# Completion semaphores for the transposed-activation loads of the later batches in a fused attention and FFN layer

A Trainium2 kernel in raw Bass, reviewed for correctness before it was run.

## The reference

~~~python
import numpy as np
import jax
import jax.numpy as jnp
def _softmax(x, axis=-1):
    return jax.nn.softmax(x, axis=axis)
def _gelu(x):
    return jax.nn.gelu(x, approximate=True)
def _silu(x):
    return jax.nn.silu(x)
def _sigmoid(x):
    return jax.nn.sigmoid(x)
def _layernorm(x, axis=-1, eps=1e-05):
    m = jnp.mean(x, axis=axis, keepdims=True)
    v = jnp.var(x, axis=axis, keepdims=True)
    return (x - m) / jnp.sqrt(v + eps)
def _scatter_add(tgt, idx, src, axis=0):
    return tgt.at[idx].add(src)
def _segment_sum(src, seg, n):
    return jax.ops.segment_sum(src, seg, n)
kernel_name = 'mk_seq_postln_d1_jaxref_r8_e421c1'
def setup_inputs(seed: int=0):
    np.random.seed(seed)
    _w = jnp.asarray
    def _L0_attn_setup():
        import jax, jax.numpy as jnp
        import numpy as np
        NEG_INF = -1e+30
        def rotary_pos_emb(x):
            B, T, H, D = x.shape
            exponents = (jnp.arange(0, D, 2)[:D // 2] // D).astype(jnp.float32)
            freqs = 1.0 / jnp.power(jnp.float32(1000.0), exponents)
            theta = jnp.arange(T, dtype=jnp.float32)[:, None] * freqs[None, :]
            cos = jnp.cos(theta)[None, :, None, :]
            sin = jnp.sin(theta)[None, :, None, :]
            xr = x.astype(jnp.float32).reshape(B, T, H, D // 2, 2)
            x0, x1 = (xr[..., 0], xr[..., 1])
            out = jnp.stack([x0 * cos - x1 * sin, x0 * sin + x1 * cos], axis=-1)
            return out.reshape(B, T, H, D).astype(x.dtype)
        def attention_fwd(x, wq, wk, wv, wo, n_heads=32):
            B, T, C = x.shape
            hd = C // n_heads
            xq = (x @ wq.T).reshape(B, T, n_heads, hd)
            xk = (x @ wk.T).reshape(B, T, n_heads, hd)
            xv = (x @ wv.T).reshape(B, T, n_heads, hd)
            xq = rotary_pos_emb(xq)
            xk = rotary_pos_emb(xk)
            scale = hd ** (-0.5)
            scores = jnp.einsum('bqhd,bkhd->bhqk', xq, xk) * scale
            causal = jnp.tril(jnp.ones((T, T), dtype=bool))
            scores = jnp.where(causal[None, None], scores, NEG_INF)
            probs = jax.nn.softmax(scores.astype(jnp.float32), axis=-1).astype(xq.dtype)
            out = jnp.einsum('bhqk,bkhd->bqhd', probs, xv).reshape(B, T, C)
            return out @ wo.T
        key = jax.random.key(seed)
        ks = jax.random.split(key, 5)
        B, T, C = (2, 256, 512)
        s = 0.02
        return {'x': jax.random.normal(ks[0], (B, T, C), jnp.float32), 'wq': jax.random.normal(ks[1], (C, C), jnp.float32) * s, 'wk': jax.random.normal(ks[2], (C, C), jnp.float32) * s, 'wv': jax.random.normal(ks[3], (C, C), jnp.float32) * s, 'wo': jax.random.normal(ks[4], (C, C), jnp.float32) * s}
    _L0_attn_in = _L0_attn_setup()
    def _L0_ffn_setup():
        import jax, jax.numpy as jnp
        import numpy as np
        HIDDEN = 512
        INTER = 1376
        def _ternary_quantize(w):
            scale = jnp.mean(jnp.abs(w))
            return jnp.clip(jnp.round(w / scale), -1.0, 1.0) * scale
        key = jax.random.key(seed)
        kx, kg, ku, kd = jax.random.split(key, 4)
        x = jax.random.normal(kx, (2, 256, HIDDEN), dtype=jnp.float32)
        w_gate = _ternary_quantize(jax.random.normal(kg, (INTER, HIDDEN), dtype=jnp.float32) * 0.02)
        w_up = _ternary_quantize(jax.random.normal(ku, (INTER, HIDDEN), dtype=jnp.float32) * 0.02)
        w_down = _ternary_quantize(jax.random.normal(kd, (HIDDEN, INTER), dtype=jnp.float32) * 0.02)
        return {'x': x, 'w_gate': w_gate, 'w_up': w_up, 'w_down': w_down}
    _L0_ffn_in = _L0_ffn_setup()
    _d = {'L0_attn_x': _L0_attn_in['x'], 'L0_attn_wq': _L0_attn_in['wq'], 'L0_attn_wk': _L0_attn_in['wk'], 'L0_attn_wv': _L0_attn_in['wv'], 'L0_attn_wo': _L0_attn_in['wo'], 'L0_ffn_w_gate': _L0_ffn_in['w_gate'], 'L0_ffn_w_up': _L0_ffn_in['w_up'], 'L0_ffn_w_down': _L0_ffn_in['w_down']}
    _x0 = _d['L0_attn_x']
    _d['L0_attn_x'] = jax.random.normal(jax.random.fold_in(jax.random.key(seed), 1), (4, 256, 512), dtype=_x0.dtype)
    del _x0
    return _d
def reference(L0_attn_x, L0_attn_wq, L0_attn_wk, L0_attn_wv, L0_attn_wo, L0_ffn_w_gate, L0_ffn_w_up, L0_ffn_w_down):
    def _L0_attn_ref(x, wq, wk, wv, wo):
        import jax, jax.numpy as jnp
        import numpy as np
        NEG_INF = -1e+30
        def rotary_pos_emb(x):
            B, T, H, D = x.shape
            exponents = (jnp.arange(0, D, 2)[:D // 2] // D).astype(jnp.float32)
            freqs = 1.0 / jnp.power(jnp.float32(1000.0), exponents)
            theta = jnp.arange(T, dtype=jnp.float32)[:, None] * freqs[None, :]
            cos = jnp.cos(theta)[None, :, None, :]
            sin = jnp.sin(theta)[None, :, None, :]
            xr = x.astype(jnp.float32).reshape(B, T, H, D // 2, 2)
            x0, x1 = (xr[..., 0], xr[..., 1])
            out = jnp.stack([x0 * cos - x1 * sin, x0 * sin + x1 * cos], axis=-1)
            return out.reshape(B, T, H, D).astype(x.dtype)
        def attention_fwd(x, wq, wk, wv, wo, n_heads=32):
            B, T, C = x.shape
            hd = C // n_heads
            xq = (x @ wq.T).reshape(B, T, n_heads, hd)
            xk = (x @ wk.T).reshape(B, T, n_heads, hd)
            xv = (x @ wv.T).reshape(B, T, n_heads, hd)
            xq = rotary_pos_emb(xq)
            xk = rotary_pos_emb(xk)
            scale = hd ** (-0.5)
            scores = jnp.einsum('bqhd,bkhd->bhqk', xq, xk) * scale
            causal = jnp.tril(jnp.ones((T, T), dtype=bool))
            scores = jnp.where(causal[None, None], scores, NEG_INF)
            probs = jax.nn.softmax(scores.astype(jnp.float32), axis=-1).astype(xq.dtype)
            out = jnp.einsum('bhqk,bkhd->bqhd', probs, xv).reshape(B, T, C)
            return out @ wo.T
        return attention_fwd(x, wq, wk, wv, wo)
    def _L0_ffn_ref(x, w_gate, w_up, w_down):
        import jax, jax.numpy as jnp
        import numpy as np
        HIDDEN = 512
        INTER = 1376
        def _ternary_quantize(w):
            scale = jnp.mean(jnp.abs(w))
            return jnp.clip(jnp.round(w / scale), -1.0, 1.0) * scale
        xf = x.astype(jnp.float32) / 128.0
        gate = jnp.einsum('bsh,ih->bsi', xf, w_gate)
        up = jnp.einsum('bsh,ih->bsi', xf, w_up)
        inter = jax.nn.silu(gate) * up
        inter_q = jnp.trunc(jnp.clip(inter * 128.0, -128.0, 127.0)).astype(jnp.int8)
        down = jnp.einsum('bsi,hi->bsh', inter_q.astype(jnp.float32), w_down)
        out = jnp.trunc(jnp.clip(down * 128.0, -128.0, 127.0)).astype(jnp.int8)
        return out
    x = L0_attn_x
    x = _layernorm(x + _L0_attn_ref(x, L0_attn_wq, L0_attn_wk, L0_attn_wv, L0_attn_wo), axis=-1)
    x = _layernorm(x + _L0_ffn_ref(x, L0_ffn_w_gate, L0_ffn_w_up, L0_ffn_w_down), axis=-1)
    return x
_drawn_inputs = setup_inputs
def setup_inputs(seed=0):
    import zlib
    import numpy as np
    out = dict(_drawn_inputs(seed))
    spreads = {}
    factors = {'L0_attn_wq': 8.0, 'L0_attn_wk': 7.902}
    for name, (base, spread) in spreads.items():
        noise = np.random.default_rng([zlib.crc32(name.encode()), seed]).standard_normal(out[name].shape)
        drawn = base * np.exp(spread * noise) if base else spread * noise
        out[name] = jnp.asarray(drawn.astype(out[name].dtype))
    for name, factor in factors.items():
        out[name] = (out[name] * factor).astype(out[name].dtype)
    return out
~~~

## The kernel before

This version failed with a semaphore race:

~~~text
SemaphoreRace: SP (I-76) increments semaphore 117:s_xt_in from 16 to 32 and is not ordered after Activation (I-545)'s wait for it >= 16, which can be met by SP (I-63) (incremented it to 16) and also by this update: on hardware the wait may pass after either.
~~~

Parts that the change does not touch are left out, as marked.

~~~python
import concourse.bass as bass
from concourse import mybir
from contextlib import ExitStack
F32 = mybir.dt.float32
F32R = mybir.dt.float32r
BF16 = mybir.dt.bfloat16
ALU = mybir.AluOpType
ACT = mybir.ActivationFunctionType
AX = mybir.AxisListType
P = 128
B, T, C, H, D = 4, 256, 512, 32, 16
INTER = 1376
NI = -(-INTER // P)
NT = T // P
NTT = B * NT
NC = C // P
SW = 3 * P
BIG = 1.0e30
SLOT = 8 * D
SROWS = 6 * D
QPAIR = 2
OCT = 8
PAIRS = H // QPAIR
OCTS = H // OCT
NP = B * PAIRS
NO = B * OCTS
NQ = NP // 2
MROWS = SROWS + 2 * OCT
Q_AT = (slice(0, 3), slice(3, 6, 2), slice(4, 5))
K_AT = (slice(2, 5), slice(1, 6, 4), slice(0, 1))
PIECE1, PIECE2 = 2, 5
QUARTER = 0.25
TO_HALVES = 2.0 ** 23 - 512
TO_WHOLES = 1024 - QUARTER
FROM_WHOLES = -(2.0 ** 23 + 512)
EPS = 1e-5
HALF = 512
NHALF = B * T // HALF
K_ID = 0
K_MASK = K_ID + P
K_ROT = K_MASK + P
K_HALF = K_ROT + 4 * NT
NK = K_HALF + 1
LAG_ST, LAG_PV, LAG_M = 7, 10, 5
R_PTS = 8
DENSE = [("proj", m, 0, (0, 1, 4, 5, 0, 1)[m], -1, 0) for m in range(6)]
TURN = []
for b in range(B):
    g = b * PAIRS
    if b + 1 < B:
        DENSE += [("proj", m, b + 1, m % 2, g + 1 + 2 * m, 2) for m in range(6)]
    else:
        DENSE += [("yt", t, 0, t % 2, g + 1 + t, 1) for t in range(4)]
        DENSE += [("gate", 0, 0, 0, g + 5, 2), ("up", 0, 0, 1, g + 7, 2), ("gate", 1, 0, 0, g + 9, 2), ("up", 1, 0, 1, g + 11, 2)]
    if b:
        DENSE += [("outp", 0, b - 1, 0, g + 13, 2), ("outp", 1, b - 1, 1, g + 15, 1)]
    for s in range(PAIRS):
        if (g + s) >= LAG_M and (g + s - LAG_M) % 4 == 0:
            TURN.append(("max", 0, (g + s - LAG_M) // 4, g + s))
        for kind, n, at in (("back", 0, 1), ("back", 1, 2), ("chan", 0, 3), ("back", 2, 9), ("back", 3, 10), ("chan", 1, 11)):
            if b and s == at:
                TURN.append((kind, n, b - 1, g + s))
DENSE += [("yt", 4, 0, 0, NP + 3, 1), ("yt", 5, 0, 1, NP + 4, 1), ("outp", 0, B - 1, 0, NP + 9, 0), ("outp", 1, B - 1, 1, NP + 9, 0),
          ("yt", 6, 0, 0, NP + 9, 0), ("yt", 7, 0, 1, NP + 9, 0)]
TURN += [("max", 0, NO - 1, NP + 1), ("back", 0, B - 1, NP + 1), ("back", 1, B - 1, NP + 2), ("chan", 0, B - 1, NP + 3),
         ("back", 2, B - 1, NP + 9), ("back", 3, B - 1, NP + 9), ("chan", 1, B - 1, NP + 9)]
STEPS = NP + LAG_PV - 1
def chunks(item):
    return NC if item[0] in ("proj", "outp", "gate", "up") else 1
def ended(g):
    return [i for i in DENSE if i[4] >= 0 and i[4] + i[5] - 1 == g]
def turned(g):
    return [i for i in TURN if i[3] == g and i[0] != "max"]
UNITS = [(0, c, 1) for c in range(NC)] + [(w, c, 2) for w in (1, 2, 3) for c in range(0, NC, 2)]
def layer(nc, xT, x, wqkvo, wgu, wd, consts, out):
    ctx = ExitStack()
    with ctx:
        def sb(name, shape, dt, where=ctx):
            return where.enter_context(nc.sbuf_tensor(name, shape, dt))
        K = sb("K", [P, NK], F32)
        ident = K[:, K_ID:K_ID + P]
        Y03 = sb("Y03", [P, 4 * C], F32)
        XH, XR, XL = [None] * 2, [None] * 2, [None] * 2
        with ExitStack() as phy:
            XH[1] = sb("XH1", [P, NC, T], F32R, phy)
            with ExitStack() as phx:
                XR[1] = sb("XR1", [P, NC, T], F32, phx)
            XL[1] = sb("XL1", [P, NC, T], F32R, phy)
        Y47 = sb("Y47", [P, 4 * C], F32)
        mz = sb("mz", [P, 2, 8], F32)
        sz = sb("sz", [P, 2, 6], F32)
        def y_tile(t):
            return (Y03, Y47)[t // 4][:, (t % 4) * C:(t % 4 + 1) * C]
        ph1 = ctx.enter_context(ExitStack())
        WQH = sb("WQH", [P, 3, NC, C], F32R, ph1)
        WQL = sb("WQL", [P, 3, NC, C], F32R, ph1)
        XH[0] = sb("XH0", [P, NC, T], F32R, ph1)
        with ExitStack() as phx:
            XR[0] = sb("XR0", [P, NC, T], F32, phx)
        XL[0] = sb("XL0", [P, NC, T], F32R, ph1)
        T1 = sb("T1", [P, C], F32, ph1)
        RQ = sb("RQ", [P, 4, C], F32, ph1)
        QS = sb("QS", [P, 2, NT, H // 2 * P], BF16, ph1)
        QT = [sb(f"QT{o}", [P, 2, OCT, T], BF16, ph1) for o in range(OCTS)]
        with ExitStack() as ph0:
            w_raw = sb("w_raw", [P, 4, NC, C], F32, ph0)
        PTS = sb("PTS", [P, R_PTS, SW], F32, ph1)
        OT = sb("OT", [P, H // 4, T], F32, ph1)
        ON = sb("ON", [P, NT, C], F32, ph1)
        OH = sb("OH", [P, NC, T], F32R, ph1)
        OL = sb("OL", [P, NC, T], F32R, ph1)
        V = sb("V", [P, 2, NT, H, 32], F32, ph1)
        WOH = sb("WOH", [P, NC, C], F32R, ph1)
        WOL = sb("WOL", [P, NC, C], F32R, ph1)
        RES = sb("RES", [P, NT, C], F32, ph1)
        MT = sb("MT", [P, 2, T], BF16, ph1)
        MP = sb("MP", [P, 2, NT, 2, OCT], BF16, ph1)
        nb = sb("nb", [P, 2, NT, OCT], F32, ph1)
        identb = sb("identb", [P, NT, P], BF16, ph1)
        maskb = sb("maskb", [P, NT, P], BF16, ph1)
        rden = sb("rden", [P, 4, H // 2], F32, ph1)
        mv = sb("mv", [P, NT, 8], F32, ph1)
        st = sb("st", [P, NT, 6], F32, ph1)
        ph1.close()
        with ExitStack() as ph3:
            d_sb = sb("d_sb", [P, 2, C], F32, ph3)
            d_c = sb("d_c", [P, 2, C], F32, ph3)
            d_a = sb("d_a", [P, 2, C], F32, ph3)
            d_s = sb("d_s", [P, 2, C], F32, ph3)
            d_n = sb("d_n", [P, 2, 2, C], F32, ph3)
            z = sb("z", [P, 2, C], F32, ph3)
            o = sb("o", [P, 2, C], F32, ph3)
        NS = 4
        GH = sb("GH", [P, NS, 2 * NC * P], F32R)
        GL = sb("GL", [P, NS, 2 * NC * P], F32R)
        gu_raw = sb("gu_raw", [P, 2, 2 * NC * P], F32)
        YH = [sb("YH0", [P, NC, HALF], F32R)]
        YL = [sb("YL0", [P, NC, HALF], F32R)]
        f_sil = sb("f_sil", [P, 2, HALF], F32)
        f_v = sb("f_v", [P, 4, HALF], F32)
        f_c = sb("f_c", [P, HALF], F32)
        f_a = sb("f_a", [P, HALF], F32)
        f_s = sb("f_s", [P, HALF], F32)
        f_n = sb("f_n", [P, 2, HALF], F32)
        wd_raw = sb("wd_raw", [P, 2, C], F32)
        YH.append(sb("YH1", [P, NC, HALF], F32R))
        YL.append(sb("YL1", [P, NC, HALF], F32R))
        IQ = sb("IQ", [P, NI * B * T], F32R)
        DH = sb("DH", [P, NI, C], F32R)
        DL = sb("DL", [P, NI, C], F32R)
        bank = [ctx.enter_context(nc.psum_tensor(f"bank{i}", [P, 512], F32)) for i in range(4)]
        s_pair = ctx.enter_context(nc.psum_tensor("s_pair", [P, 2, 512], F32))
        st_pair = ctx.enter_context(nc.psum_tensor("st_pair", [P, 2, 512], F32))
        bank += [s_pair[:, 0, :], s_pair[:, 1, :], st_pair[:, 0, :], st_pair[:, 1, :]]
        bAV, bTR = bank[2], bank[3]
        bD, bG, bU = bank[2:4], bank[4:6], bank[6:8]
        names = """w_in0 w_in1 w_in2 w_in3 w_in4 w_in5 w_in6 w_in7 w_in8 w_in9 k_in x_in0 x_in1 x_in2 x_in3 xh0 xl0 xt_in xn_in gu_in0 gu_in1 wd_in0 wd_in1
                   ident mask pads v_init w_hi w_lo v_lo xh xl
                   proj t1 rope hi rest mid lo v_sb stk0 stk1 stk2 stk3 sc mx mp0 mp mt_t mt_c mq0 mq1 stt pr pv ot ob rd on oT oh ol yp
                   res ln_dve ln_var ln_rstd y_out yt yh yl
                   gu_hi gu_lo wd_hi wd_lo g_mm u_mm gu_out sil uv f_clip f_abs f_sgn f_whole iq
                   dn d_out o_clip o_abs o_sgn o_whole o_dve z_var z_rstd z_out stored0 stored1""".split()
        S = {n: ctx.enter_context(nc.semaphore("s_" + n)) for n in names}
        block = ctx.enter_context(nc.Block())
        def wait(eng, name, value):
            if not (isinstance(value, int) and value <= 0):
                eng.wait_ge(S[name], value)
        def slots(n, m, half, at):
            a, t = divmod(m, NT)
            return QS[:, a, t, :].rearrange("p (h k d) -> p h k d", k=8, d=D)[:, :, at, :]
        def rotated(m, half):
            heads = slice(half * (H // 2), (half + 1) * (H // 2))
            return RQ[:, m, :].rearrange("p (h o d) -> p h o d", o=1, d=D)[:, heads, :, :]
        @block.sync
        def _(sp):
            def load_xt(b):
                wait(sp, "proj", (b - 1) * 6)
                sp.dma_start(XR[b % 2][:, :, :], xT[b].rearrange("(c p) t -> p c t", p=P)).then_inc(S["xt_in"], 16)
            def load_xn(b):
                wait(sp, "y_out", b * NT)
                sp.dma_start(RES[:, :, :], x[b].rearrange("(t p) c -> p t c", p=P)).then_inc(S["xn_in"], 16)
            def stacks(k):
                b, o = divmod(k, OCTS)
                sp.wait_ge(S["lo"], b * 8 + (o // 2) * 4 + 4)
                wait(sp, "stt", 4 * (k - OCTS) + 4)
                for a in range(2):
                    for t in range(NT):
                        sp.dma_start_transpose(QT[o][:, a, :, t * P:(t + 1) * P],
                                               QS[:, a, t, (o % 2) * OCT * P:(o % 2 + 1) * OCT * P]).then_inc(S[f"stk{o}"], 16)
            def maxima(g):
                sp.wait_ge(S["mt_c"], g + 1)
                sp.dma_start(QT[g % OCTS][SROWS:MROWS, 0, :, :],
                             MT[0:2 * OCT, g % 2, :].rearrange("p (o t) -> p o t", o=1).broadcast_to((2 * OCT, OCT, T))).then_inc(S[f"mq{g % 2}"], 16)
            def load_gu(i, slot):
                wait(sp, "proj", 6 * B)
                wait(sp, "gu_lo", i - 1)
                sp.dma_start(gu_raw[:, slot, :], wgu[bass.ds(i, 1)].rearrange("o p n -> p (o n)")).then_inc(S[f"gu_in{slot}"], 16)
            def load_wd(i, slot):
                wait(sp, "wd_lo", i - 1)
                sp.dma_start(wd_raw[:, slot, :], wd[bass.ds(i, 1)].rearrange("o p n -> p (o n)")).then_inc(S[f"wd_in{slot}"], 16)
            for c in range(NC):
                sp.dma_start(XR[0][:, c, :], xT[0, c * P:(c + 1) * P]).then_inc(S[f"x_in{c}"], 16)
            for u in range(NC, len(UNITS)):
                w, c, n = UNITS[u]
                sp.dma_start(w_raw[:, w, c:c + n, :], wqkvo[w, c * P:(c + n) * P].rearrange("(c p) n -> p c n", p=P)).then_inc(S[f"w_in{u}"], 16)
                if u == NC + 1:
                    sp.dma_start(K[:, :], consts).then_inc(S["k_in"], 16)
            load_xt(1)
            load_xn(0)
            for k in range(OCTS):
                stacks(k)
                if k == 1:
                    load_xt(2)
            maxima(0)
            for k in range(OCTS, NO):
                maxima(k - 3)
                stacks(k)
                if k == 5:
                    load_xt(3)
                if k == 10:
                    load_xn(1)
                if k == 13:
                    load_gu(0, 0)
                    load_gu(1, 1)
                if k == 14:
                    load_xn(2)
                    load_gu(2, 0)
                if k == 15:
                    load_gu(3, 1)
            maxima(NO - 3)
            for i in range(OCTS):
                sp.wait_ge(S[f"stk{i}"], 64 * B)
            load_wd(0, 0)
            load_wd(1, 1)
            maxima(NO - 2)
            maxima(NO - 1)
            load_xn(B - 1)
            load_gu(4, 0)
            load_gu(5, 1)
            load_wd(2, 0)
            load_wd(3, 1)
            with sp.Fori(NS + 2, NI - 1, 2) as i:
                for u in range(2):
                    load_gu(i + u, u)
                    load_wd(i + u - 2, u)
            load_gu(NI - 1, 0)
            for i in range(NI - 3, NI):
                load_wd(i, i % 2)
            for t in range(NTT):
                sp.wait_ge(S["z_out"], t + 1)
                sp.dma_start(out[t * P:(t + 1) * P, :], o[:, t % 2, :]).then_inc(S[f"stored{t % 2}"], 16)
            for r in range(2):
                sp.wait_ge(S[f"stored{r}"], 16 * NTT // 2)
        @block.gpsimd
        def _(pool):
            for i in range(2):
                nc.gpsimd.memset(V[:, i, :, :, :], 0.0).then_inc(S["v_init"], 1)
                pool.wait_ge(S["v_init"], 2 * i + 1)
                nc.gpsimd.memset(V[:, i, :, :, D:D + 1], 1.0).then_inc(S["v_init"], 1)
            def split_gu(i, raw, slot):
                pool.wait_ge(S["gu_hi"], i + 1)
                nc.gpsimd.tensor_tensor(GL[:, slot, :], gu_raw[:, raw, :], GH[:, slot, :].bitcast(F32), ALU.subtract).then_inc(S["gu_lo"], 1)
            def split_wd(i, slot):
                pool.wait_ge(S["wd_hi"], i + 1)
                at = bass.ds(i, 1)
                nc.gpsimd.tensor_tensor(DL[:, at, :].rearrange("p o n -> p (o n)"), wd_raw[:, slot, :],
                                        DH[:, at, :].rearrange("p o n -> p (o n)").bitcast(F32), ALU.subtract).then_inc(S["wd_lo"], 1)
            def x_lo(n):
                pool.wait_ge(S["xh"], n)
                nc.gpsimd.tensor_tensor(XL[n % 2][:, :, :], XR[n % 2][:, :, :], XH[n % 2][:, :, :].bitcast(F32), ALU.subtract).then_inc(S["xl"], 1)
            def rest(n, half, m):
                pool.wait_ge(S["hi"], n * 8 + half * 4 + m + 1)
                nc.gpsimd.tensor_tensor(rotated(m, half), rotated(m, half), slots(n, m, half, slice(PIECE1, PIECE1 + 1)), ALU.subtract).then_inc(S["rest"], 1)
            def rstd(n, t):
                pool.wait_ge(S["ln_var"], n * NT + t + 1)
                nc.gpsimd.tensor_tensor(mv[:, t, 3:4], mv[:, t, 2:3], K[:, K_HALF:K_HALF + 1], ALU.pow).then_inc(S["ln_rstd"], 1)
            for u in (6, 7):
                pool.wait_ge(S["w_hi"], u + 1)
                c = slice(UNITS[u][1], UNITS[u][1] + 2)
                nc.gpsimd.tensor_tensor(WQL[:, 2, c, :], w_raw[:, 2, c, :], WQH[:, 2, c, :].bitcast(F32), ALU.subtract).then_inc(S["v_lo"], 1)
            for m in range(4):
                rest(0, 0, m)
            x_lo(1)
            for m in range(4):
                rest(0, 1, m)
            for g in range(STEPS):
                b, s = divmod(g, PAIRS)
                if 0 < b < B:
                    for m in {1: [0], 2: [1, 2], 3: [3]}.get(s, []):
                        rest(b, 1, m)
                if b + 1 < B:
                    for m in {9: [0, 1], 10: [2], 11: [3]}.get(s, []):
                        rest(b + 1, 0, m)
                if b + 2 < B and s == 13:
                    x_lo(b + 2)
                if 1 < b <= B and s in (0, 1):
                    rstd(b - 2, s)
                if b == B - 1 and s in (1, 3, 5, 9):
                    i = (1, 3, 5, 9).index(s)
                    split_gu(i, i % 2, i)
            rstd(B - 1, 0)
            rstd(B - 1, 1)
            split_wd(0, 0)
            split_wd(1, 1)
            split_gu(4, 0, 0)
            split_wd(2, 0)
            split_gu(5, 1, 1)
            split_wd(3, 1)
            with pool.Fori(NS, NI - 3, 2) as i:
                for u in range(2):
                    split_gu(i + u + 2, u, u)
                    split_wd(i + u, u)
            split_gu(NI - 1, 0, 0)
            for i in range(NI - 3, NI):
                split_wd(i, i % 2)
            for t in range(NTT):
                pool.wait_ge(S["z_var"], t + 1)
                nc.gpsimd.tensor_tensor(mz[:, t % 2, 3:4], mz[:, t % 2, 2:3], K[:, K_HALF:K_HALF + 1], ALU.pow).then_inc(S["z_rstd"], 1)
        @block.scalar
        def _(act):
            def w_hi(u):
                w, c, n = UNITS[u]
                act.wait_ge(S[f"w_in{u}"], 16)
                nc.scalar.activation(WQH[:, w, c:c + n, :] if w < 3 else WOH[:, c:c + n, :], w_raw[:, w, c:c + n, :], ACT.Copy).then_inc(S["w_hi"], 1)
            def x_hi_first(c):
                act.wait_ge(S[f"x_in{c}"], 16)
                nc.scalar.activation(XH[0][:, c, :], XR[0][:, c, :], ACT.Copy).then_inc(S["xh0"], 1)
            def x_hi(n):
                act.wait_ge(S["xt_in"], n * 16)
                wait(act, "proj", (n - 1) * 6)
                nc.scalar.activation(XH[n % 2][:, :, :], XR[n % 2][:, :, :], ACT.Copy).then_inc(S["xh"], 1)
            def sine(n, m, at):
                a, t = divmod(m, NT)
                act.wait_ge(S["proj"], n * 6 + m + 1)
                wait(act, "rope", n * 4 + m)
                sin = K[:, K_ROT + 4 * t + 2 * a + 1:K_ROT + 4 * t + 2 * a + 2]
                nc.scalar.activation(T1[:, :], bank[at][:, :], ACT.Copy, scale=sin).then_inc(S["t1"], 1)
            def values(n, t, at):
                act.wait_ge(S["proj"], n * 6 + 4 + t + 1)
                wait(act, "pv", (n - 1) * (H // 4))
                act.wait_ge(S["v_init"], 4)
                nc.scalar.activation(V[:, n % 2, t, :, 0:D], bank[at][:, :].rearrange("p (h d) -> p h d", d=D), ACT.Copy).then_inc(S["v_sb"], 1)
            def first_piece(n, half, m):
                act.wait_ge(S["rope"], n * 4 + m + 1)
                for i in range(2):
                    wait(act, f"stk{i}" if half else f"stk{2 + i}", 64 * (n + half))
                at = (Q_AT, K_AT)[m // NT][0]
                nc.scalar.activation(slots(n, m, half, at), rotated(m, half).broadcast_to((P, H // 2, 3, D)), ACT.Copy).then_inc(S["hi"], 1)
            def second_piece(n, half, m):
                act.wait_ge(S["rest"], n * 8 + half * 4 + m + 1)
                at = (Q_AT, K_AT)[m // NT][1]
                nc.scalar.activation(slots(n, m, half, at), rotated(m, half).broadcast_to((P, H // 2, 2, D)), ACT.Copy).then_inc(S["mid"], 1)
            def max_out(g):
                act.wait_ge(S["mt_t"], g + 1)
                wait(act, f"mq{g % 2}", 16 * (g // 2))
                nc.scalar.activation(MT[0:2 * OCT, g % 2, :], bTR[0:2 * OCT, 0:P].bitcast(BF16), ACT.Copy).then_inc(S["mt_c"], 1)
            def exps(p):
                act.wait_ge(S["stt"], p + 1)
                wait(act, "pv", (2 * p - R_PTS) // 4 + 1)
                u = 2 * p % R_PTS
                nc.scalar.activation(PTS[:, u:u + 2, :], st_pair[:, :, 0:SW], ACT.Exp, scale=-1.0).then_inc(S["pr"], 1)
            def pv_out(q):
                act.wait_ge(S["pv"], q + 1)
                n, g = divmod(q, H // 4)
                wait(act, "ob", n * 4 - (NT if g < H // 8 else 0))
                nc.scalar.activation(OT[:, g, :], bAV[:, 0:T], ACT.Copy).then_inc(S["ot"], 1)
            def chan_hi(n, k):
                act.wait_ge(S["oT"], n * 2 + k + 1)
                wait(act, "yp", n * NT)
                nc.scalar.activation(OH[:, 2 * k:2 * k + 2, :], bTR[:, :].rearrange("p (c t) -> p c t", c=2), ACT.Copy).then_inc(S["oh"], 1)
            def y_hi(t, at):
                half, r = divmod(t, NTT // NHALF)
                act.wait_ge(S["yt"], t + 1)
                nc.scalar.activation(YH[half][:, :, r * P:(r + 1) * P], bank[at][:, :].rearrange("p (c t) -> p c t", c=NC), ACT.Copy).then_inc(S["yh"], 1)
            def evacuate(item):
                kind, n, b, at = item[:4]
                if kind == "proj" and n < 4:
                    sine(b, n, at)
                elif kind == "proj":
                    values(b, n - 4, at)
                elif kind == "yt":
                    y_hi(n, at)
                elif kind == "gate":
                    act.wait_ge(S["g_mm"], n + 1)
                    act.wait_ge(S["lo"], 8 * B)
                    nc.scalar.activation(f_sil[:, n, :], bank[at][:, :], ACT.Copy).then_inc(S["gu_out"], 1)
                elif kind == "up":
                    act.wait_ge(S["u_mm"], n + 1)
                    for i in range(OCTS):
                        act.wait_ge(S[f"stk{i}"], 64 * B)
                    nc.scalar.activation(f_v[:, n, :], bank[at][:, :], ACT.Copy).then_inc(S["gu_out"], 1)
            def split_gu(i, raw, slot, used):
                act.wait_ge(S[f"gu_in{raw}"], (i - raw) * 8 + 16)
                wait(act, "u_mm", used)
                nc.scalar.activation(GH[:, slot, :], gu_raw[:, raw, :], ACT.Copy).then_inc(S["gu_hi"], 1)
            def split_wd(i, slot):
                act.wait_ge(S[f"wd_in{slot}"], (i - slot) * 8 + 16)
                nc.scalar.activation(DH[:, bass.ds(i, 1), :].rearrange("p o n -> p (o n)"), wd_raw[:, slot, :], ACT.Copy).then_inc(S["wd_hi"], 1)
            for c in range(NC):
                act.dma_start(w_raw[:, 0, c, :], wqkvo[0, c * P:(c + 1) * P]).then_inc(S[f"w_in{c}"], 16)
            for c in range(NC):
                x_hi_first(c)
                w_hi(c)
            w_hi(4)
            w_hi(5)
            act.wait_ge(S["k_in"], 16)
            for name, dst, at in (("ident", identb, K_ID), ("mask", maskb, K_MASK)):
                twice = K[:, at:at + P].rearrange("p (o k) -> p o k", o=1).broadcast_to((P, NT, P))
                nc.scalar.activation(dst[:, :, :], twice, ACT.Copy).then_inc(S[name], 1)
            for m in range(4):
                sine(0, m, DENSE[m][3])
                w_hi(6 + m)
                first_piece(0, 0, m)
                if m:
                    second_piece(0, 0, m - 1)
            second_piece(0, 0, 3)
            for t in range(NT):
                values(0, t, t)
            x_hi(1)
            for m in range(4):
                first_piece(0, 1, m)
                if m:
                    second_piece(0, 1, m - 1)
            second_piece(0, 1, 3)
            for g in range(STEPS):
                b, s = divmod(g, PAIRS)
                if LAG_M <= g <= NP + 1 and (g - LAG_M) % 4 == 0:
                    max_out((g - LAG_M) // 4)
                if LAG_ST <= g < NP + LAG_ST:
                    exps(g - LAG_ST)
                if g >= LAG_PV and g % 2 == 0:
                    pv_out((g - LAG_PV) // 2)
                if 0 < b < B:
                    for m in {1: [0], 2: [1, 2], 3: [3]}.get(s, []):
                        first_piece(b, 1, m)
                        if m:
                            second_piece(b, 1, m - 1)
                    if s == 3:
                        second_piece(b, 1, 3)
                if b + 1 < B:
                    for m in {9: [0, 1], 10: [2], 11: [3]}.get(s, []):
                        first_piece(b + 1, 0, m)
                        if m:
                            second_piece(b + 1, 0, m - 1)
                    if s == 11:
                        second_piece(b + 1, 0, 3)
                if b + 2 < B and s == 12:
                    x_hi(b + 2)
                for item in turned(g):
                    if item[0] == "chan":
                        chan_hi(item[2], item[1])
                for item in ended(g):
                    evacuate(item)
                if b == B - 1 and s in (0, 2, 4, 8):
                    i = (0, 2, 4, 8).index(s)
                    split_gu(i, i % 2, i, 0)
            def silu(n, slot):
                src = f_sil[:, slot, :] if isinstance(n, int) and n < 2 else bG[slot][:, :]
                act.wait_ge(S["g_mm"], n + 1)
                if isinstance(n, int) and n < 2:
                    act.wait_ge(S["gu_out"], 2 * n + 1)
                elif isinstance(n, int) and n < 4:
                    act.wait_ge(S["uv"], n - 1)
                nc.scalar.activation(f_sil[:, slot, :], src, ACT.Silu, scale=1.0 / 128).then_inc(S["sil"], 1)
            def magnitude_and_sign(n):
                act.wait_ge(S["f_clip"], n + 1)
                nc.scalar.activation(f_a[:, :], f_c[:, :], ACT.Abs).then_inc(S["f_abs"], 1)
                nc.scalar.activation(f_s[:, :], f_c[:, :], ACT.Sign).then_inc(S["f_sgn"], 1)
            silu(0, 0)
            silu(1, 1)
            chan_hi(B - 1, 1)
            magnitude_and_sign(0)
            silu(2, 0)
            silu(3, 1)
            for item in DENSE[-2:]:
                evacuate(item)
            magnitude_and_sign(1)
            act.wait_ge(S["y_out"], NTT)
            magnitude_and_sign(2)
            split_wd(0, 0)
            magnitude_and_sign(3)
            split_wd(1, 1)
            for n in range(NS, 2 * NS):
                silu(n, n % 2)
                magnitude_and_sign(n)
                if n in (5, 6):
                    split_gu(n - 1, (n - 1) % 2, (n - 1) % 2, n)
                    split_wd(n - 3, (n - 3) % 2)
            with act.Fori(NS, NI - 3, 2) as i:
                for u in range(2):
                    for half in range(NHALF):
                        silu(NHALF * (i + u) + half, half)
                        magnitude_and_sign(NHALF * (i + u) + half)
                    split_gu(i + u + 2, u, u, NHALF * (i + u + 1))
                    split_wd(i + u, u)
            for i in (NI - 3, NI - 2, NI - 1):
                for half in range(NHALF):
                    silu(NHALF * i + half, half)
                    magnitude_and_sign(NHALF * i + half)
                if i == NI - 3:
                    split_gu(NI - 1, 0, 0, NHALF * (NI - 2))
                split_wd(i, i % 2)
            for t in range(NTT):
                r = t % 2
                act.wait_ge(S["dn"], t + 1)
                if t >= 2:
                    act.wait_ge(S["o_clip"], t - 1)
                nc.scalar.activation(d_sb[:, r, :], bD[r][:, :], ACT.Copy, scale=128.0).then_inc(S["d_out"], 1)
                act.wait_ge(S["o_clip"], t + 1)
                nc.scalar.activation(d_a[:, r, :], d_c[:, r, :], ACT.Abs).then_inc(S["o_abs"], 1)
                nc.scalar.activation(d_s[:, r, :], d_c[:, r, :], ACT.Sign).then_inc(S["o_sgn"], 1)
        @block.vector
        def _(dve):
            def w_lo(u):
                w, c, n = UNITS[u]
                dve.wait_ge(S["w_hi"], u + 1)
                c = slice(c, c + n)
                hi, lo = (WQH[:, w, c, :], WQL[:, w, c, :]) if w < 3 else (WOH[:, c, :], WOL[:, c, :])
                nc.vector.tensor_tensor(lo, w_raw[:, w, c, :], hi.bitcast(F32), ALU.subtract).then_inc(S["w_lo"], 1)
            def rotate(n, m, at):
                a, t = divmod(m, NT)
                dve.wait_ge(S["t1"], n * 4 + m + 1)
                wait(dve, "lo", (n - 1) * 8 + 4 + m + 1)
                cos = K[:, K_ROT + 4 * t + 2 * a:K_ROT + 4 * t + 2 * a + 1]
                src = bank[at][:, :].rearrange("p (h e d) -> p h e d", e=2, d=D // 2)
                sn = T1[:, :].rearrange("p (h e d) -> p h e d", e=2, d=D // 2)
                dst = RQ[:, m, :].rearrange("p (h e d) -> p h e d", e=2, d=D // 2)
                nc.vector.scalar_tensor_tensor(out=dst[:, :, 0, :], in0=src[:, :, 0, :], scalar=cos, in1=sn[:, :, 1, :],
                                               op0=ALU.mult, op1=ALU.subtract)
# ... lines 530 to 565 left out
            def residual(n, t, at):
                dve.wait_ge(S["xn_in"], n * 16 + 16)
                dve.wait_ge(S["yp"], n * NT + t + 1)
                nc.vector.tensor_tensor(RES[:, t, :], bank[at][:, :], RES[:, t, :], ALU.add).then_inc(S["res"], 1)
# ... lines 570 to 603 left out
            for c in range(NC):
                dve.wait_ge(S["xh0"], c + 1)
                nc.vector.tensor_tensor(XL[0][:, c, :], XR[0][:, c, :], XH[0][:, c, :].bitcast(F32), ALU.subtract).then_inc(S["xl0"], 1)
                w_lo(c)
            w_lo(4)
            w_lo(5)
            dve.wait_ge(S["k_in"], 16)
            for m in range(4):
                rotate(0, m, DENSE[m][3])
# ... lines 613 to 711 left out
        def _(pe):
# ... lines 713 to 732 left out
            def dense(item, c):
# ... lines 734 to 737 left out
                if what == "proj":
                    w, t = divmod(n, NT)
                    if m == 0:
                        pe.wait_ge(S["xl0"], c + 1)
                    elif c == 0:
                        pe.wait_ge(S["xh"], m)
# ... lines 744 to 921 left out
def kernel(**inputs):
# ... lines 923 to 945 left out
    for name, v in (("xT", xs.transpose(0, 2, 1)), ("x", xs), ("wqkvo", wqkvo), ("wgu", gu), ("wd", wd), ("consts", k)):
        v = np.ascontiguousarray(v)
        arrays[name] = v
        args.append(nc.dram_tensor(name, v.shape, mybir.dt.from_np(v.dtype), kind="ExternalInput").ap())
    args.append(nc.dram_tensor("out", (B * T, C), F32, kind="ExternalOutput").ap())
# ... lines 951 to 954 left out
~~~

## The change

The SP queue prefetches the transposed activations of batches 1 to 3 into two alternating `XR` buffers, and ScalarE turns each into the high part `XH`. The two buffers now have one completion semaphore each, `xt_in0` and `xt_in1`, in place of one counter for the whole stream. `load_xt` raises the semaphore of its buffer, and `x_hi` waits on the same one with a count that grows once per reuse of that buffer. The early prefetch of batch 2 keeps its place between the first stacks.

~~~diff
--- before.py
+++ after.py
@@ -153,9 +153,9 @@
         st_pair = ctx.enter_context(nc.psum_tensor("st_pair", [P, 2, 512], F32))
         bank += [s_pair[:, 0, :], s_pair[:, 1, :], st_pair[:, 0, :], st_pair[:, 1, :]]
         bAV, bTR = bank[2], bank[3]
         bD, bG, bU = bank[2:4], bank[4:6], bank[6:8]
-        names = """w_in0 w_in1 w_in2 w_in3 w_in4 w_in5 w_in6 w_in7 w_in8 w_in9 k_in x_in0 x_in1 x_in2 x_in3 xh0 xl0 xt_in xn_in gu_in0 gu_in1 wd_in0 wd_in1
+        names = """w_in0 w_in1 w_in2 w_in3 w_in4 w_in5 w_in6 w_in7 w_in8 w_in9 k_in x_in0 x_in1 x_in2 x_in3 xh0 xl0 xt_in0 xt_in1 xn_in gu_in0 gu_in1 wd_in0 wd_in1
                    ident mask pads v_init w_hi w_lo v_lo xh xl
                    proj t1 rope hi rest mid lo v_sb stk0 stk1 stk2 stk3 sc mx mp0 mp mt_t mt_c mq0 mq1 stt pr pv ot ob rd on oT oh ol yp
                    res ln_dve ln_var ln_rstd y_out yt yh yl
                    gu_hi gu_lo wd_hi wd_lo g_mm u_mm gu_out sil uv f_clip f_abs f_sgn f_whole iq
@@ -174,9 +174,9 @@
         @block.sync
         def _(sp):
             def load_xt(b):
                 wait(sp, "proj", (b - 1) * 6)
-                sp.dma_start(XR[b % 2][:, :, :], xT[b].rearrange("(c p) t -> p c t", p=P)).then_inc(S["xt_in"], 16)
+                sp.dma_start(XR[b % 2][:, :, :], xT[b].rearrange("(c p) t -> p c t", p=P)).then_inc(S[f"xt_in{b % 2}"], 16)
             def load_xn(b):
                 wait(sp, "y_out", b * NT)
                 sp.dma_start(RES[:, :, :], x[b].rearrange("(t p) c -> p t c", p=P)).then_inc(S["xn_in"], 16)
             def stacks(k):
@@ -325,9 +325,9 @@
             def x_hi_first(c):
                 act.wait_ge(S[f"x_in{c}"], 16)
                 nc.scalar.activation(XH[0][:, c, :], XR[0][:, c, :], ACT.Copy).then_inc(S["xh0"], 1)
             def x_hi(n):
-                act.wait_ge(S["xt_in"], n * 16)
+                act.wait_ge(S[f"xt_in{n % 2}"], (n + 1) // 2 * 16)
                 wait(act, "proj", (n - 1) * 6)
                 nc.scalar.activation(XH[n % 2][:, :, :], XR[n % 2][:, :, :], ACT.Copy).then_inc(S["xh"], 1)
             def sine(n, m, at):
                 a, t = divmod(m, NT)
~~~

## The check

The check is the build for the chip, then a run in the instruction-level simulator with its race detector on. The run must end, and the outputs must be finite and agree with the reference within bounds. The ways it can end:

A. it passes
B. a data race: two accesses to the same memory (SBUF, PSUM or DRAM) that nothing orders, a PSUM bank conflict among them
C. a semaphore race: a wait that different increments can meet, or an increment or clear that is not ordered with a wait and can change what the wait sees
D. deadlock or hang: instructions wait on each other for ever, whether the build finds the cycle, the simulator stops, or the run times out
E. NaN or inf turns up in an output or on the way
F. wrong values: finite, but they differ from the reference by more than the check allows
G. a read of memory that was never written or still holds another tile's data, or an access out of bounds
H. the build refuses the kernel: no space, an operand or instruction that the hardware rules do not allow, or a check of the builder such as low-precision accumulation
I. the chip stops the program with an error

## The review, before the run

**Old fault.** `load_xt(2)` waits only for `proj` >= 6. Batch 0's projections do not depend on `x_hi(1)`, so its +16 could arrive before ScalarE had passed its wait for 16. The DMA page of the Trainium skill advises one semaphore per in-flight slot, since each transfer's increments land piecemeal.

**New counts.** The loads are `load_xt(1)`, `(2)` and `(3)`.
- Load 1 takes `xt_in1` from 0 to 16. `x_hi(1)` waits for (1+1)//2*16 = 16.
- Load 2 takes `xt_in0` from 0 to 16. `x_hi(2)` waits for 3//2*16 = 16, and nothing else raises `xt_in0`.
- Load 3 takes `xt_in1` from 16 to 32. `x_hi(3)` waits for 4//2*16 = 32.

Batch 0 uses `x_in0` to `x_in3`, so neither counter has another source.

**Is load 3 ordered after the wait for 16?** `load_xt(3)` runs `wait(sp, "proj", 12)`. `proj` reaches 12 only when batch 1's six projections finish. Their first chunk does `pe.wait_ge(S["xh"], m)` with m = 1, and `xh` becomes 1 when `x_hi(1)` completes, after its wait. The chain ScalarE wait, `xh`, PE, `proj`, SP is closed.

**Data under the semaphores.**
- `XL[i]` is allocated after `XR[i]` is released, so the two share bytes. A load into `XR` therefore overwrites an `XL` that PE reads.
- `load_xt(2)` waits for `proj` >= 6, so PE has finished with batch 0's `XL[0]`. Those matmuls waited for `xl0`, which follows `xh0`, so the ScalarE and VectorE reads of `XR[0]` are also done.
- `load_xt(3)` is covered the same way by `proj` >= 12, provided that PE waits for `xl` in the omitted lines.
- `XH[n % 2]` is rewritten after `wait(act, "proj", (n - 1) * 6)`, which covers its readers two batches back.
- `x_lo(n)` waits for `xh` >= n before its in-place subtraction.

**Deadlock.** SP stands at `load_xt(2)` until `proj` = 6, which needs neither `stacks(2)` nor `x_hi(1)`. `load_xt(3)` sits after `stacks(5)`, which waits for `stt` >= 8, near step 14. Batch 1's last projection ends at step 12 and `x_hi(3)` comes at step 28.

**Other shared DMA counters.**
- `xn_in`: `load_xn(b)` waits for `y_out` >= 2b, which should follow both residual waits of the previous batch.
- `stk0` to `stk3`: each is waited only at whole multiples of 64, for four transposes. The next round waits for `stt` and for a later `lo`, which follows the ScalarE waits in program order.
- `mq0` and `mq1`: `maxima(g+2)` needs `mt_c` >= g+3, whose PE transpose is at step 4g+13. Group g's first `stt` is at step 4g+7.
- `gu_in*` and `wd_in*`: each reload waits for the low split of the piece two before it. The counts (i - raw)*8+16 give 16, 32 and so on.

**Names and resources.** The list grows from 97 to 98 semaphores. The old report numbered `xt_in`, the eighteenth name, as 117, so numbering starts at 100 and ends at 197, below 256. Both f-strings yield declared names, and no shown line still uses `xt_in`. SBUF and PSUM layouts, shapes and arithmetic are unchanged.

**Least trusted place.** The old run stopped on a prologue race, so later stages may not have been exercised in this form. The omitted VectorE and PE parts hold the waits for `xl`, `stk`, `mq` and the PSUM banks. A second fault there, most likely another ordering fault, is the main remaining risk. The visible chains give no sign of one.

Chances: A 74%, B 7%, C 8%, D 3%, E 1%, F 4%, G 1%, H 1%, I 1%.

Forecast: A.

## The result

The version deadlocked.

~~~text
DeadlockException: Deadlock detected!
simulate(): machine quiescent with 15 timeline(s) still parked — deadlock:
  core 0 I-1158: parked on SemWait { wait: SyncWait { sync_type: semaphore, id: 169, ant_name: Some("s_yt"), wait_mode: sem_ge_imm, wait_value: Some(7), wait_reg: None }, receive_overhead_ns: 8 }
  core 0 I-1160: parked on DeviceAcquire { device: Engine { engine: Activation, component: WAIT_STAGE }, role: OTHER, parts: DeviceParts { mask: 65535, mode: 0 } }
  core 0 I-1162: parked on DeviceAcquire { device: Engine { engine: Activation, component: WAIT_STAGE }, role: OTHER, parts: DeviceParts { mask: 65535, mode: 0 } }
  core 0 I-1997: parked on SemWait { wait: SyncWait { sync_type: semaphore, id: 179, ant_name: Some("s_sil"), wait_mode: sem_ge_imm, wait_value: Some(1), wait_reg: None }, receive_overhead_ns: 11 }
  core 0 I-222: parked on SemWait { wait: SyncWait { sync_type: semaphore, id: 175, ant_name: Some("s_wd_lo"), wait_mode: sem_ge_imm, wait_value: Some(1), wait_reg: None }, receive_overhead_ns: 0 }
  core 0 I-396: parked on SemWait { wait: SyncWait { sync_type: semaphore, id: 166, ant_name: Some("s_ln_var"), wait_mode: sem_ge_imm, wait_value: Some(7), wait_reg: None }, receive_overhead_ns: 35 }
  core 0 I-398: parked on DeviceAcquire { device: Engine { engine: Pool, component: WAIT_STAGE }, role: OTHER, parts: DeviceParts { mask: 65535, mode: 0 } }
  core 0 I-400: parked on DeviceAcquire { device: Engine { engine: Pool, component: WAIT_STAGE }, role: OTHER, parts: DeviceParts { mask: 65535, mode: 0 } }
  core 0 I-402: parked on DeviceAcquire { device: Engine { engine: Pool, component: WAIT_STAGE }, role: OTHER, parts: DeviceParts { mask: 65535, mode: 0 } }
  core 0 I-404: parked on DeviceAcquire { device: Engine { engine: Pool, component: WAIT_STAGE }, role: OTHER, parts: DeviceParts { mask: 65535, mode: 0 } }
  core 0 I-406: parked on DeviceAcquire { device: Engine { engine: Pool, component: WAIT_STAGE }, role: OTHER, parts: DeviceParts { mask: 65535, mode: 0 } }
  core 0 I-408: parked on DeviceAcquire { device: Engine { engine: Pool, component: WAIT_STAGE }, role: OTHER, parts: DeviceParts { mask: 65535, mode: 0 } }
  core 0 I-410: parked on DeviceAcquire { device: Engine { engine: Pool, component: WAIT_STAGE }, role: OTHER, parts: DeviceParts { mask: 65535, mode: 0 } }
  core 0 I-412: parked on DeviceAcquire { device: Engine { engine: Pool, component: WAIT_STAGE }, role: OTHER, parts: DeviceParts { mask: 65535, mode: 0 } }
[cut]
~~~

## The repair

A later version passed the same check. Against the failing version:

~~~diff
--- before.py
+++ after.py
@@ -62,19 +62,19 @@
                 TURN.append((kind, n, b - 1, g + s))
 DENSE += [("yt", 4, 0, 0, NP + 3, 1), ("yt", 5, 0, 1, NP + 4, 1), ("outp", 0, B - 1, 0, NP + 9, 0), ("outp", 1, B - 1, 1, NP + 9, 0),
           ("yt", 6, 0, 0, NP + 9, 0), ("yt", 7, 0, 1, NP + 9, 0)]
 TURN += [("max", 0, NO - 1, NP + 1), ("back", 0, B - 1, NP + 1), ("back", 1, B - 1, NP + 2), ("chan", 0, B - 1, NP + 3),
          ("back", 2, B - 1, NP + 9), ("back", 3, B - 1, NP + 9), ("chan", 1, B - 1, NP + 9)]
 STEPS = NP + LAG_PV - 1
 def chunks(item):
     return NC if item[0] in ("proj", "outp", "gate", "up") else 1
 def ended(g):
-    return [i for i in DENSE if i[4] >= 0 and i[4] + i[5] - 1 == g]
+    return [i for i in DENSE if i[5] and i[4] + i[5] - 1 == g]
 def turned(g):
     return [i for i in TURN if i[3] == g and i[0] != "max"]
 UNITS = [(0, c, 1) for c in range(NC)] + [(w, c, 2) for w in (1, 2, 3) for c in range(0, NC, 2)]
 def layer(nc, xT, x, wqkvo, wgu, wd, consts, out):
     ctx = ExitStack()
     with ctx:
         def sb(name, shape, dt, where=ctx):
             return where.enter_context(nc.sbuf_tensor(name, shape, dt))
         K = sb("K", [P, NK], F32)
~~~

## Why

The fault is in `ended`, a helper the change does not touch.

`return [i for i in DENSE if i[4] >= 0 and i[4] + i[5] - 1 == g]` computes the last step of a dense item as start plus duration minus one. Four tail items have duration 0 and start `NP + 9`: `outp` 0 and 1 of the last batch, and `("yt", 6, 0, 0, NP + 9, 0)` and `("yt", 7, 0, 1, NP + 9, 0)`. A start of `NP + 9` places them after the main loop. With `NP` = 64, their formula gives 73 + 0 - 1 = 72. `STEPS = NP + LAG_PV - 1` is 73, so the loop runs g = 0 to 72 and step 72 matches them. The test `i[4] >= 0` excludes only the first batch's projections, whose start is -1.

At g = 72 ScalarE therefore runs `for item in ended(g): evacuate(item)` on all four. `evacuate` does nothing for `outp`, but for `yt` it calls `y_hi(6, 0)` and `y_hi(7, 1)`. `y_hi(6, 0)` waits for `S["yt"]` >= 7, the value on which I-1158 is parked. The same two items are evacuated again later by `for item in DENSE[-2:]:`.

In ScalarE's code order the loop comes first. Then come `silu(0, 0)`, `silu(1, 1)`, `chan_hi(B - 1, 1)`, and only later `DENSE[-2:]`. The message shows which of the two calls is stuck. I-1997 still waits for `s_sil` >= 1, so `silu(0, 0)` has not completed, and I-1158 is the call inside the loop.

The holder of that wait lies behind it:

- `y_hi(6, 0)` needs the transpose of output tile 6, which needs the last batch's layer norm.
- That norm needs `rstd(B - 1, 0)` on GpSimd, parked on `s_ln_var` >= 3*2 + 0 + 1 = 7.
- `ln_var` 7 comes after `residual(3, 0, ...)`, which waits for `yp` >= 7, the last batch's output projection.
- That projection contracts over all channels, so it needs the half that `chan_hi(B - 1, 1)` writes.
- `chan_hi(B - 1, 1)` stands behind `y_hi(6, 0)` on the same in-order engine.

A second chain, which is a ring if the last batch's norm work stands behind I-1997 on its engine, goes through `sil`: I-1997 waits for `silu(0, 0)`, also behind `y_hi(6, 0)`. The message does not name the engine of I-1997. VectorE is likely, as the user of the silu result.

The rest follows. SP's I-222 on `s_wd_lo` >= 1 is `load_wd(2, 0)`. It waits for GpSimd's `split_wd(0, 0)`, which follows `rstd(B - 1, 0)`. The parked Activation and Pool entries on `WAIT_STAGE` fit instructions queued behind a blocked one.

The repair replaces `i[4] >= 0` with `i[5]`, so items of duration 0 never count as ended in the loop. `y_hi(6)` and `y_hi(7)` then run once, after `chan_hi(B - 1, 1)`. The version passed, so this cures the fault. The first batch's projections also have duration 0 and stay excluded; their formula gives -2 and never matched a step.

The `xt_in0`/`xt_in1` split has nothing to do with the deadlock and remains in the passing version. It removed the race that stopped the earlier run; the faulty `ended` was already there.

The evidence does not settle the exact PE and VectorE waits between `yp`, `ln_var`, `y_out` and `yt`, since those lines are left out. It also does not show whether those engines call `ended` and were affected in their own order.

## On a chip

A chip would hang too: ScalarE would wait for `yt` >= 7 ahead of the `chan_hi` on which that count depends, and the skill's PSUM page calls its queue strict FIFO. The Trainium skill's "Debugging Trainium Hangs" lists unsatisfiable semaphore waits as a cause of kernel hangs, and such a run would end in a timeout; the chip run itself is not run.

## The review in hindsight

The "Deadlock" paragraph follows only the `load_xt` loads: "SP stands at `load_xt(2)` until `proj` = 6" and then `load_xt(3)`. It does not trace the rest of the schedule, which the change leaves alone, for a ring. The review did use the end formula, correctly, for "Batch 1's last projection ends at step 12", but did not apply it to the tail items with duration 0.

The code shown was enough. `NP + 9 + 0 - 1` is 72, the last g of a loop of 73 steps. ScalarE would then call `y_hi(6)` there and again through `DENSE[-2:]`, and the repeated call alone shows that the schedule is off. `chan_hi(B - 1, 1)` after the loop closes the ring.

The closing paragraph rightly noted that "later stages may not have been exercised in this form". It then placed the risk of a second fault in the omitted parts and wrote "The visible chains give no sign of one", while the fault was in visible lines. The counting of `xt_in0` and `xt_in1` was right, and the repaired version keeps it.

## What to carry to other kernels

When a change removes an early failure, code after the point where the old run stopped may never have been exercised, so trace the tail as if it were new. In a schedule table, put the sentinel rows (duration 0, start past the end) through every helper that filters on step numbers, and compare the result with the last loop index. If one item is handled both inside a loop and explicitly after it, check that only one path takes it. On an in-order engine, check that no wait stands ahead of an instruction its producer depends on.
